# Start-up order of the constant loads on the sync queue, and the matmul order of the last head group on the tensor queue

A Trainium2 kernel in raw Bass for eight cores, reviewed for correctness before it was run.

## The reference

~~~python
import numpy as np
import jax
import jax.numpy as jnp
def _softmax(x, axis=-1):
    return jax.nn.softmax(x, axis=axis)
def _gelu(x):
    return jax.nn.gelu(x, approximate=True)
def _silu(x):
    return jax.nn.silu(x)
def _sigmoid(x):
    return jax.nn.sigmoid(x)
def _layernorm(x, axis=-1, eps=1e-5):
    m = jnp.mean(x, axis=axis, keepdims=True)
    v = jnp.var(x, axis=axis, keepdims=True)
    return (x - m) / jnp.sqrt(v + eps)
def _scatter_add(tgt, idx, src, axis=0):
    return tgt.at[idx].add(src)
def _segment_sum(src, seg, n):
    return jax.ops.segment_sum(src, seg, n)
kernel_name = 'mk_seq_postln_d1_jaxref_4096_a33fb0'
def setup_inputs(seed: int = 0):
    np.random.seed(seed)
    _w = jnp.asarray
    def _L0_attn_setup():
        import jax, jax.numpy as jnp
        import numpy as np
        BH = 32
        BW = 32
        key = jax.random.key(seed)
        k1, k2, k3, k4 = jax.random.split(key, 4)
        B, S, K, N = (2, 2048, 4096, 4096)
        data = jax.random.normal(k1, (B, S, K), dtype=jnp.float32)
        weight = jax.random.normal(k2, (N, K), dtype=jnp.float32) * 0.02
        bias = jax.random.normal(k3, (N,), dtype=jnp.float32) * 0.02
        Nb, Kb = (N // BH, K // BW)
        block_on = jax.random.uniform(k4, (Nb, Kb)) < 0.3
        mask = jnp.repeat(jnp.repeat(block_on, BH, axis=0), BW, axis=1).astype(jnp.int32)
        return {'data': data, 'mask': mask, 'weight': weight, 'bias': bias}
    _L0_attn_in = _L0_attn_setup()
    def _L0_ffn_setup():
        import jax, jax.numpy as jnp
        import numpy as np
        E = 8
        R = 16
        TOP_K = 2
        SCALING = 32.0 / 16.0
        D_IN = 4096
        D_OUT = 4096
        key = jax.random.key(seed)
        ks = jax.random.split(key, 6)
        x = jax.random.normal(ks[0], (4, 2048, D_IN), jnp.float32)
        Wb = jax.random.normal(ks[1], (D_OUT, D_IN), jnp.float32) * 0.02
        bias = jax.random.normal(ks[2], (D_OUT,), jnp.float32) * 0.02
        Wr = jax.random.normal(ks[3], (E, D_IN), jnp.float32) * 0.01
        A = jax.random.normal(ks[4], (E, R, D_IN), jnp.float32) * (1.0 / np.sqrt(D_IN))
        Bm = jax.random.normal(ks[5], (E, D_OUT, R), jnp.float32) * 0.01
        return {'x': x, 'Wb': Wb, 'bias': bias, 'Wr': Wr, 'A': A, 'Bm': Bm}
    _L0_ffn_in = _L0_ffn_setup()
    _d = {
        "L0_attn_data": _L0_attn_in["data"],
        "L0_attn_mask": _L0_attn_in["mask"],
        "L0_attn_weight": _L0_attn_in["weight"],
        "L0_attn_bias": _L0_attn_in["bias"],
        "L0_ffn_Wb": _L0_ffn_in["Wb"],
        "L0_ffn_bias": _L0_ffn_in["bias"],
        "L0_ffn_Wr": _L0_ffn_in["Wr"],
        "L0_ffn_A": _L0_ffn_in["A"],
        "L0_ffn_Bm": _L0_ffn_in["Bm"],
    }
    _x0 = _d["L0_attn_data"]
    _d["L0_attn_data"] = jax.random.normal(jax.random.fold_in(jax.random.key(seed), 1), (4, 4096, 4096), dtype=_x0.dtype)
    del _x0
    return _d
def reference(L0_attn_data, L0_attn_mask, L0_attn_weight, L0_attn_bias, L0_ffn_Wb, L0_ffn_bias, L0_ffn_Wr, L0_ffn_A, L0_ffn_Bm):
    def _L0_attn_ref(data, mask, weight, bias):
        import jax, jax.numpy as jnp
        import numpy as np
        BH = 32
        BW = 32
        N, K = weight.shape
        Nb, Kb = (N // BH, K // BW)
        bm = mask.reshape(Nb, BH, Kb, BW).sum(axis=(1, 3)) > 0
        wb = weight.reshape(Nb, BH, Kb, BW) * bm[:, None, :, None].astype(weight.dtype)
        w = wb.reshape(N, K)
        out = jnp.einsum('bsk,nk->bsn', data, w) + bias
        return out
    def _L0_ffn_ref(x, Wb, bias, Wr, A, Bm):
        import jax, jax.numpy as jnp
        import numpy as np
        E = 8
        R = 16
        TOP_K = 2
        SCALING = 32.0 / 16.0
        D_IN = 4096
        D_OUT = 4096
        xf = x.reshape(-1, x.shape[-1])
        T = xf.shape[0]
        logits = xf @ Wr.T
        probs = jax.nn.softmax(logits, axis=-1)
        topk_p, topk_i = jax.lax.top_k(probs, TOP_K)
        topk_p = topk_p / jnp.sum(topk_p, axis=-1, keepdims=True)
        w = jnp.zeros((T, E), xf.dtype).at[jnp.arange(T)[:, None], topk_i].add(topk_p)
        h = jnp.einsum('ti,eri->ter', xf, A)
        lora = jnp.einsum('ter,te,eor->to', h, w, Bm) * SCALING
        base = xf @ Wb.T + bias
        out = (base + lora).reshape(*x.shape[:-1], D_OUT)
        return out
    x = L0_attn_data
    x = _layernorm(x + _L0_attn_ref(x, L0_attn_mask, L0_attn_weight, L0_attn_bias), axis=-1)
    x = _layernorm(x + _L0_ffn_ref(x, L0_ffn_Wb, L0_ffn_bias, L0_ffn_Wr, L0_ffn_A, L0_ffn_Bm), axis=-1)
    return x
~~~

## The kernel before

This version passed the check below.

~~~python
import contextlib
import numpy as np
import ml_dtypes
import concourse.bass as bass
import concourse.mybir as mybir
from concourse.bass_utils import run_bass_kernel_spmd
F32 = mybir.dt.float32
BF16 = mybir.dt.bfloat16
I32 = mybir.dt.int32
AX = mybir.AxisListType.X
ALU = mybir.AluOpType
AF = mybir.ActivationFunctionType
BF = ml_dtypes.bfloat16
D = 4096
KT = D // 128
T = 2048
TW = 512
NTC = T // TW
E = 8
R = 16
ER = E * R
EPS = 1e-5
NCORES = 8
NW = 4
WT = KT + 1
NB = 4
NST = 4
NXR = 4
NSQ = 2
NO = 4
GRP = 4
def make_units():
    u = [(0, n, tc) for tc in range(4) for n in range(GRP)]
    u += [(0, n, tc) for n in range(GRP, KT - GRP) for tc in range(4)]
    u += [(0, n, tc) for tc in (0, 1) for n in range(KT - GRP, KT)]
    u += [(0, n, tc) for n in range(KT - GRP, KT) for tc in (2, 3)]
    u += [(1, n, tc) for tc in (0, 1) for n in range(GRP)]
    u += [(1, n, tc) for n in range(GRP, KT) for tc in (0, 1)]
    u += [(2, n, tc) for n in range(KT - GRP) for tc in (2, 3)]
    u += [(2, n, tc) for tc in (2, 3, 3) for n in range(KT - GRP, KT)]
    return u
UNITS = make_units()
NO_OF = {u: i + 1 for i, u in enumerate(UNITS)}
L1_UNITS = 128
STATS_AT = (117, 126, 137, 148, 195, 212)
STATS_KT = {126: 8, 212: 28}
SUM_AT = {4 * n - 4: n for n in range(GRP, KT - GRP)}
SUM_AT.update({107: KT - 4, 109: KT - 3, 111: KT - 2, 113: KT - 1})
CLEAR_AT = {4 * n - 2: n for n in range(GRP, KT - GRP)}
CLEAR_AT.update({108: KT - 4, 110: KT - 3, 112: KT - 2, 114: KT - 1})
LOW_RANK_AT = {165: 2, 172: 3}
NORM_AT = {}
for _p in range(16):
    NORM_AT.setdefault((118, 118, 118, 119, 119, 120, 120, 121, 121, 122, 122,
                        123, 123, 124, 124, 124)[_p], []).append((0, _p))
    NORM_AT.setdefault(138 + _p // 2, []).append((2, _p))
    NORM_AT.setdefault(149 + _p // 2, []).append((3, _p))
for _p in range(7):
    NORM_AT.setdefault((126, 126, 126, 127, 127, 128, 128)[_p], []
                       ).append((1, _p))
for _p in range(11, 16):
    NORM_AT.setdefault((129, 129, 129, 130, 130)[_p - 11], []).append((1, _p))
POOL_SUMS = [i for i in range(117, 137) if i not in (129, 133)]
L2A_END = 192
NUNITS = len(UNITS)
HALF = TW // 2
FIRST_HALF = range(252, 256)
SECOND_HALF = range(256, 260)
def span(i):
    if i in FIRST_HALF:
        return slice(0, HALF)
    if i in SECOND_HALF:
        return slice(HALF, TW)
    return slice(0, TW)
PARTS = ((0, 4), (4, 6), (6, 8))
GROUPS = 64
PART_AT = {254: (0, 0), 257: (24, 1)}
TURN_AT = {254: ((16, 0), (24, 1), (31, 2))}
for _u in range(255, 261):
    _g = 3 + 5 * (_u - 255)
    TURN_AT[_u] = tuple((3 + 6 * _k, _g + _k) for _k in range(5) if _g + _k < 32)
def tile_no(ph, n):
    return ph * KT + n
LAST_OF_TILE = {}
for _i, (_ph, _n, _tc) in enumerate(UNITS):
    LAST_OF_TILE[tile_no(_ph, _n)] = _i + 1
def build_program():
    nc = bass.Bass("TRN2", target_bir_lowering=False,
                   dynamic_dma_scratch_size=8192)
    def dram_in(name, shape, dt=F32):
        return nc.dram_tensor(name, shape, dt, kind="ExternalInput").ap()
    xk = dram_in("xk", [NTC, 8, 128, 4 * TW])
    mask = dram_in("mask", [KT, 128, 4096], I32)
    w0 = dram_in("w0", [KT, 128, KT * 128])
    wb = dram_in("wb", [KT, 128, WT * 128])
    ba = dram_in("ba", [128, KT])
    bf_ = dram_in("bf", [128, KT])
    wr = dram_in("wr", [128, KT * E])
    am = dram_in("am", [128, KT * ER])
    out = nc.dram_tensor("out", [2, KT, 128, TW], F32,
                         kind="ExternalOutput").ap()
    outt = nc.dram_tensor("outt", [8, 128, D], F32, kind="ExternalOutput").ap()
    rdr = nc.dram_tensor("rdr", [NTC, KT, 128, TW], BF16, kind="Internal").ap()
    udr = nc.dram_tensor("udr", [2, KT, 128, TW], BF16, kind="Internal").ap()
    identc = nc.inline_tensor(np.eye(128, dtype=BF), name="identc").ap()
    onesc = nc.inline_tensor(np.ones((128, 128), dtype=np.float32),
                             name="onesc").ap()
    selm = np.zeros((128, E), dtype=np.float32)
    for j in range(4):
        selm[32 * j:32 * j + E] = np.eye(E, dtype=np.float32)
    selc = nc.inline_tensor(selm, name="selc").ap()
    with contextlib.ExitStack() as st:
        sem = lambda name: st.enter_context(nc.semaphore(name))
        sbuf = lambda name, shape, dt: st.enter_context(
            nc.sbuf_tensor(name, shape, dt))
        psum = lambda name: st.enter_context(
            nc.psum_tensor(name, [128, 512], F32))
        X = sbuf("X", [128, NTC * KT * TW], BF16)
        wt = [sbuf(f"wt{i}", [128, WT * 128], BF16) for i in range(NW)]
        ovA = sbuf("ovA", [128, 4096], BF16)
        ovB = sbuf("ovB", [128, 4096], BF16)
        mstg = [ovA[:, i * 2048:(i + 1) * 2048] for i in range(2)]
        at = ovA[:, :]
        ostg = [ovA[:, i * 1024:(i + 1) * 1024].bitcast(F32) for i in range(NO)]
        xres = [ovB[:, i * TW:(i + 1) * TW] for i in range(NXR)]
        g_t = ovB[:, 0:2048]
        wx = ovB[:, 2048:2560]
        wnx = ovB[:, 2560:3072]
        stg = [sbuf(f"stg{i}", [128, TW], BF16) for i in range(NST)]
        S1 = sbuf("S1", [128, T], F32)
        S2 = sbuf("S2", [128, T], F32)
        sq = [sbuf(f"sq{i}", [128, TW], F32) for i in range(NSQ)]
        tmp = sbuf("tmp", [128, 2 * TW], F32)
        rstd = sbuf("rstd", [128, TW], F32)
        nmr = sbuf("nmr", [128, TW], F32)
        lgT = sbuf("lgT", [128, TW], F32)
        ident = sbuf("ident", [128, 128], BF16)
        onesf = sbuf("onesf", [128, 128], F32)
        sel = sbuf("sel", [128, E], F32)
        bat = sbuf("bat", [128, KT], F32)
        bft = sbuf("bft", [128, KT], F32)
        wrt = sbuf("wrt", [128, KT * E + 24], BF16)
        bs = sbuf("bs", [128, 4], F32)
        q = [sbuf(f"q{i}", [128, 4], F32) for i in range(2)]
        m1 = sbuf("m1", [128, 4], F32)
        dlt = sbuf("dlt", [128, 4 * E], F32)
        exr = sbuf("exr", [128, 4 * E], F32)
        lm = sbuf("lm", [128, 4 * E], F32)
        m2 = sbuf("m2", [128, 4], F32)
        msk = sbuf("msk", [128, 4 * E], F32)
        wv = sbuf("wv", [128, 4 * E], F32)
        smr = sbuf("smr", [128, 4], F32)
        rsr = sbuf("rsr", [128, 4], F32)
        wn = sbuf("wn", [128, 4 * E], BF16)
        mt = sbuf("mt", [128, 8], F32)
        vt = sbuf("vt", [128, 8], F32)
        rt = sbuf("rt", [128, 8], F32)
        nmt = sbuf("nmt", [128, 8], F32)
        pm = [psum(f"pm{i}") for i in range(NB)]
        ph_ = psum("ph")
        plog = psum("plog")
        pstA = psum("pstA")
        pstB = psum("pstB")
        HEAD = NTC * GRP
        side = [ph_, plog, pstA, pstB]
        def bank_of(i):
            if i < HEAD and (i // GRP) % 2:
                return side[i % NB]
            return pm[i % NB]
        def bank_user(i):
            return max(0, i - 7) if i < HEAD + NB else i - NB + 1
        def xt(tc, kt):
            o = (tc * KT + kt) * TW
            return X[:, o:o + TW]
        def fstage(g):
            tc, k = (2, 2, 0, 3)[g // 16], g % 16
            o = (tc * KT + 2 * k) * TW
            return X[:, o:o + 2 * TW].bitcast(F32)
        def xpiece(tc, p):
            o = (tc * KT + 4 * p) * TW
            return X[:, o:o + 4 * TW]
        s_x = [[sem(f"s_x{tc}_{p}") for p in range(8)] for tc in range(NTC)]
        s_r = [[sem(f"s_r{tc}_{p}") for p in range(8)] for tc in range(NTC)]
        s_w = [sem(f"s_w{i}") for i in range(NW)]
        s_mask = [sem(f"s_mask{i}") for i in range(2)]
        s_xres = [sem(f"s_xres{i}") for i in range(NXR)]
        s_spill = [sem(f"s_spill{i}") for i in range(NST)]
        s_urel = [sem(f"s_urel{i}") for i in range(NST)]
        s_out = [sem(f"s_out{i}") for i in range(NO)]
        s_at = sem("s_at")
        s_wr = sem("s_wr")
        s_const = [sem(f"s_const{i}") for i in range(5)]
        s_zero = sem("s_zero")
        s_mred = sem("s_mred")
        s_wm = sem("s_wm")
        s_unit = sem("s_unit")
        s_evict = sem("s_evict")
        s_s1 = sem("s_s1")
        s_sq = sem("s_sq")
        s_s2 = sem("s_s2")
        s_st = sem("s_st")
        s_msq = sem("s_msq")
        s_var = sem("s_var")
        s_ln = sem("s_ln")
        s_rstd = sem("s_rstd")
        s_x1 = sem("s_x1")
        s_h = sem("s_h")
        s_lg = sem("s_lg")
        s_lgc = sem("s_lgc")
        s_tok = sem("s_tok")
        s_dlt = sem("s_dlt")
        s_exp = sem("s_exp")
        s_wn = sem("s_wn")
        s_wexp = sem("s_wexp")
        s_wx = sem("s_wx")
        s_g = sem("s_g")
        s_fin = sem("s_fin")
        s_tr = sem("s_tr")
        s_fa = sem("s_fa")
        s_fv = sem("s_fv")
        s_nmt = sem("s_nmt")
        s_ot = [sem(f"s_ot{i}") for i in range(16)]
        s_v = sem("s_v")
        block = st.enter_context(nc.Block())
        tside = [ph_, pstA, pstB]
        tall = tside + pm
        def tbank(g):
            return tside[g % 3] if g < 32 else tall[(g - 32) % 7]
        @block.gpsimd
        def _(g):
            def load_mask(n):
                for h in range(2):
                    k = 2 * n + h
                    if k >= 2:
                        g.wait_ge(s_mred, k - 1)
                    g.dma_start(mstg[h], mask[n, :, h * 2048:(h + 1) * 2048]
                                ).then_inc(s_mask[h], 16)
            def load_w(ph, n):
                i = tile_no(ph, n)
                if i >= NW:
                    g.wait_ge(s_unit, LAST_OF_TILE[i - NW])
                if ph == 0:
                    g.dma_start(wt[i % NW][:, 0:KT * 128], w0[n, :, :]
                                ).then_inc(s_w[i % NW], 16)
                else:
                    g.dma_start(wt[i % NW][:, :], wb[n, :, :]
                                ).then_inc(s_w[i % NW], 16)
            def load_x(tc, p):
                g.dma_start(xpiece(tc, p), xk[tc, p, :, :]
                            ).then_inc(s_x[tc][p], 16)
            for n in (0, 1):
                load_mask(n)
                load_w(0, n)
            for p in range(3):
                load_x(0, p)
            for n in (2, 3):
                load_mask(n)
                load_w(0, n)
            for p in range(3, 8):
                load_x(0, p)
            for tc in (1, 2, 3):
                for p in range(8):
                    load_x(tc, p)
            for n in range(GRP, KT):
                load_mask(n)
                load_w(0, n)
            g.wait_ge(s_mred, 2 * KT)
            g.dma_start(at, am).then_inc(s_at, 16)
            g.wait_ge(s_zero, 1)
            g.dma_start(wrt[:, 0:KT * E], wr).then_inc(s_wr, 16)
            def sums(no):
                ph, n, tc = UNITS[no - 1]
                sl = slice(tc * TW, (tc + 1) * TW)
                g.wait_ge(s_evict, no)
                g.wait_ge(s_s1, no - 1)
                g.tensor_tensor(S1[:, sl], S1[:, sl],
                                stg[(no - 1) % NST][:, :], ALU.add
                                ).then_inc(s_s1, 1)
                g.wait_ge(s_sq, no)
                g.wait_ge(s_s2, no - 1)
                g.tensor_tensor(S2[:, sl], S2[:, sl],
                                sq[(no - 1) % NSQ][:, :], ALU.add
                                ).then_inc(s_s2, 1)
            done = 0
            for no in POOL_SUMS:
                while LAST_OF_TILE[KT + done - NW] < no:
                    load_w(1, done)
                    done += 1
                sums(no)
            for i in range(done, 2 * KT):
                load_w(1 + i // KT, i % KT)
        @block.sync
        def _(sy):
            sy.dma_start(bat[:, :], ba).then_inc(s_const[0], 16)
            sy.dma_start(bft[:, :], bf_).then_inc(s_const[1], 16)
            sy.dma_start(ident[:, :], identc).then_inc(s_const[2], 16)
            sy.dma_start(onesf[:, :], onesc).then_inc(s_const[3], 16)
            sy.dma_start(sel[:, :], selc).then_inc(s_const[4], 16)
            def reload(tc):
                sy.wait_ge(s_evict, NO_OF[(0, KT - 1, tc)])
                for p in range(8):
                    for kt in range(4 * p, 4 * p + 4):
                        i = NO_OF[(0, kt, tc)] - 1
                        sy.wait_ge(s_spill[i % NST], 16 * (i // NST + 1))
                    sy.dma_start(
                        xpiece(tc, p).rearrange("p (k t) -> p k t", t=TW),
                        rdr[tc, 4 * p:4 * p + 4, :, :].transpose([1, 0, 2])
                    ).then_inc(s_r[tc][p], 16)
            for i in range(L1_UNITS):
                _ph, n, tc = UNITS[i]
                if i >= NXR:
                    sy.wait_ge(s_evict, i - NXR + 1)
                if i % GRP == 0 and i < NTC * GRP:
                    for p in range(8):
                        sy.wait_ge(s_x[tc][p], 16)
                o = tc * KT * TW
                for b in range(4):
                    sy.dma_start(
                        xres[i % NXR][32 * b:32 * b + 32, :],
                        X[4 * n + b:4 * n + b + 1, o:o + KT * TW].rearrange(
                            "p (k t) -> p k t", t=TW)
                    ).then_inc(s_xres[i % NXR], 16)
                for c in range(2):
                    if i + 1 - NXR == NO_OF[(0, KT - 1, c)]:
                        reload(c)
            reload(2)
            reload(3)
            for k in range(64 + NST):
                if k < 64:
                    i = NO_OF[(1, k % KT, k // KT)] - 1
                    sy.wait_ge(s_spill[i % NST], 16 * (i // NST + 1))
                    if k >= NST:
                        sy.wait_ge(s_fin, k - NST + 1)
                    else:
                        sy.wait_ge(s_spill[k % NST], 16 * (L2A_END // NST))
                        sy.wait_ge(s_s1, L2A_END)
                        sy.wait_ge(s_sq, L2A_END)
                    sy.dma_start(stg[k % NST][:, :], udr[k // KT, k % KT, :, :]
                                 ).then_inc(s_urel[k % NST], 16)
                if k >= NST:
                    j = k - NST
                    sy.wait_ge(s_fin, j + 1)
                    sy.dma_start(out[j // KT, j % KT, :, :], ostg[j % NO]
                                 ).then_inc(s_out[j % NO], 16)
            for s in s_out:
                sy.wait_ge(s, 16 * 64 // NO)
            for g in range(GROUPS):
                sy.wait_ge((s_fa, s_fv)[g % 2], g // 2 + 1)
                b, q_ = g // 8, g % 8
                sy.dma_start(outt[b, :, q_ * TW:(q_ + 1) * TW], fstage(g)
                             ).then_inc(s_ot[g % 16], 16)
            for s in s_ot:
                sy.wait_ge(s, 16 * GROUPS // 16)
        @block.tensor
        def _(t):
            def stats(k, tc):
                last = NO_OF[(0 if k < 4 else 1 if tc < 2 else 2, KT - 1, tc)]
                t.wait_ge(s_s1, last)
                t.wait_ge(s_s2, last)
                if k == 0:
                    t.wait_ge(s_const[3], 16)
                elif k <= 4:
                    t.wait_ge(s_x1, 16 * k)
                else:
                    t.wait_ge(s_fin, KT * (k - 4))
                t.matmul(pstA[:, :], onesf[:, :], S1[:, tc * TW:(tc + 1) * TW],
                         start=True, stop=True)
                t.matmul(pstB[:, :], onesf[:, :], S2[:, tc * TW:(tc + 1) * TW],
                         start=True, stop=True).then_inc(s_st, 1)
            def low_rank(tc):
                if tc == 0:
                    t.wait_ge(s_at, 16)
                    t.wait_ge(s_wr, 16)
                else:
                    t.wait_ge(s_g, tc)
                for kt in range(KT):
                    if kt % 2 == 0:
                        t.wait_ge(s_x1, tc * 16 + kt // 2 + 1)
                    mm = t.matmul(ph_[:, :], at[:, kt * ER:(kt + 1) * ER],
                                  xt(tc, kt), start=(kt == 0),
                                  stop=(kt == KT - 1))
                mm.then_inc(s_h, 1)
                for kt in range(KT):
                    j = kt % 4
                    mm = t.matmul(plog[32 * j:32 * j + 32, :],
                                  wrt[:, kt * E:kt * E + 32], xt(tc, kt),
                                  start=(kt < 4), stop=(kt >= KT - 4))
                mm.then_inc(s_lg, 1)
            def by_token(tc):
                if tc == 0:
                    t.wait_ge(s_const[4], 16)
                t.wait_ge(s_lgc, tc + 1)
                for b in range(4):
                    mm = t.matmul(plog[:, b * E:(b + 1) * E],
                                  lgT[:, b * 128:(b + 1) * 128], sel[:, :],
                                  start=True, stop=True)
                mm.then_inc(s_tok, 1)
            def expand(tc):
                if tc == 0:
                    t.wait_ge(s_const[2], 16)
                t.wait_ge(s_wn, tc + 1)
                for b in range(4):
                    mm = t.matmul(plog[:, b * 128:(b + 1) * 128],
                                  wnx[:, b * ER:(b + 1) * ER], ident[:, :],
                                  start=True, stop=True)
                mm.then_inc(s_wexp, 1)
            def lora(i):
                ph, n, tc = UNITS[i]
                w = wt[tile_no(ph, n) % NW]
                sp = span(i)
                t.matmul(pm[i % NB][:, 0:sp.stop - sp.start],
                         w[:, KT * 128:(KT + 1) * 128],
                         g_t[:, tc * TW + sp.start:tc * TW + sp.stop],
                         start=False, stop=True).then_inc(s_unit, 1)
            def part_sums(j):
                last = (252, 256, 260)[j]
                t.wait_ge(s_s1, last)
                t.wait_ge(s_s2, last)
                lo, hi = PARTS[j]
                for b in range(lo, hi):
                    o = 2 * TW + b * 128
                    t.matmul(plog[:, b:b + 1], S1[:, o:o + 128], onesf[:, 0:1],
                             start=True, stop=True)
                    mm = t.matmul(plog[:, 8 + b:9 + b], S2[:, o:o + 128],
                                  onesf[:, 0:1], start=True, stop=True)
                mm.then_inc(s_st, 1)
            def turn(g):
                b, q_ = g // 8, g % 8
                if g < 3:
                    if g == 0:
                        t.wait_ge(s_fin, 64)
                        t.wait_ge(s_evict, 252)
                    last = None
                elif g < 32:
                    last = g - 3
                elif g < 35:
                    last = (30, 31, 29)[g - 32]
                elif g < 39:
                    t.wait_ge(s_evict, 257 + g - 35)
                    last = None
                else:
                    last = g - 7
                if g == 32:
                    t.wait_ge(s_evict, 256)
                if g == 48:
                    t.wait_ge(s_evict, 260)
                if last is not None:
                    t.wait_ge((s_fa, s_fv)[last % 2], last // 2 + 1)
                o = (b % 4) * 128
                for j in range(4):
                    mm = t.matmul(tbank(g)[:, j * 128:(j + 1) * 128],
                                  xt(b // 4, 4 * q_ + j)[:, o:o + 128],
                                  ident[:, :], start=True, stop=True)
                mm.then_inc(s_tr, 1)
            for tc in range(NTC):
                for p in range(8):
                    t.wait_ge(s_x[tc][p], 16)
                    for n in range(GRP):
                        i = tc * GRP + n
                        if p == 0:
                            t.wait_ge(s_wm, n + 1)
                            if bank_user(i):
                                t.wait_ge(s_evict, bank_user(i))
                        for kt in range(4 * p, 4 * p + 4):
                            mm = t.matmul(
                                bank_of(i)[:, :],
                                wt[n][:, kt * 128:(kt + 1) * 128],
                                xt(tc, kt), start=(kt == 0),
                                stop=(kt == KT - 1))
                        if p == 7:
                            mm.then_inc(s_unit, 1)
            routed = None
            for i, (ph, n, tc) in enumerate(UNITS):
                if i < HEAD:
                    continue
                slot = tile_no(ph, n) % NW
                w = wt[slot]
                if ph == 1 and n == 0:
                    low_rank(tc)
                    routed = (tc, i)
                if i in LOW_RANK_AT:
                    low_rank(LOW_RANK_AT[i])
                    routed = (LOW_RANK_AT[i], i)
                if ph == 0:
                    t.wait_ge(s_wm, n + 1)
                else:
                    t.wait_ge(s_w[slot], 16 * (tile_no(ph, n) // NW + 1))
                t.wait_ge(s_evict, bank_user(i))
                bank = bank_of(i)
                for kt in range(KT):
                    sp = span(i)
                    mm = t.matmul(bank[:, 0:sp.stop - sp.start],
                                  w[:, kt * 128:(kt + 1) * 128],
                                  xt(tc, kt)[:, sp], start=(kt == 0),
                                  stop=(ph == 0 and kt == KT - 1))
                    if routed and i == routed[1] and kt == 16:
                        by_token(routed[0])
                    if routed and i == routed[1] + 1 and kt == 8:
                        expand(routed[0])
                    if i + 1 in STATS_AT and kt == STATS_KT.get(i + 1, 16):
                        k = STATS_AT.index(i + 1)
                        stats(k, k % 4)
                    if i + 1 in PART_AT and kt == PART_AT[i + 1][0]:
                        part_sums(PART_AT[i + 1][1])
                    for at_kt, g in TURN_AT.get(i + 1, ()):
                        if kt == at_kt:
                            turn(g)
                if ph == 0:
                    mm.then_inc(s_unit, 1)
                elif ph == 1 and n == 0:
                    pass
                elif ph == 1 and n == 1 and routed[1] == i - 1:
                    t.wait_ge(s_g, tc + 1)
                    lora(i - 1)
                    lora(i)
                else:
                    if (ph, n) == (2, 0):
                        t.wait_ge(s_g, tc + 1)
                    lora(i)
            for g in range(32, 37):
                turn(g)
            part_sums(2)
            for g in range(37, GROUPS):
                turn(g)
        @block.vector
        def _(v):
            vn = [0]
            def step(inst):
                inst.then_inc(s_v, 1)
                vn[0] += 1
                v.wait_ge(s_v, vn[0])
            def sum_mask(n):
                for h in range(2):
                    v.wait_ge(s_mask[h], 16 * (n + 1))
                    v.tensor_reduce(
                        bs[:, 2 * h:2 * h + 2].unsqueeze(2),
                        mstg[h].rearrange("p (b e) -> p b e", e=1024),
                        AX, ALU.add).then_inc(s_mred, 1)
                v.wait_ge(s_mred, 2 * n + 2)
                step(v.tensor_scalar(q[n % 2][:, :], bs[:, :], 0.0, None,
                                     ALU.is_gt))
            def clear_weights(n):
                slot = n % NW
                v.wait_ge(s_w[slot], 16 * (n // NW + 1))
                w = wt[slot][:, 0:KT * 128].rearrange("p (k m) -> p k m", m=128)
                for b in range(4):
                    wsl = w[:, :, b * 32:(b + 1) * 32]
                    mm = v.tensor_scalar(wsl, wsl, q[n % 2][:, b:b + 1], None,
                                         ALU.mult)
                    if b < 3:
                        mm.then_inc(s_v, 1)
                        vn[0] += 1
                    else:
                        v.wait_ge(s_v, vn[0])
                        mm.then_inc(s_wm, 1)
            def evict(i):
                ph, n, tc = UNITS[i]
                sp = span(i)
                bank = bank_of(i)[:, 0:sp.stop - sp.start]
                sqr = sq[i % NSQ][:, 0:sp.stop - sp.start]
                v.wait_ge(s_unit, i + 1)
                if ph == 2:
                    dst = xt(tc - 2, n)[:, sp]
                else:
                    dst = stg[i % NST][:, :]
                    if i >= NST:
                        v.wait_ge(s_s1, i - NST + 1)
                        v.wait_ge(s_sq, i - NST + 1)
                        v.wait_ge(s_spill[i % NST], 16 * (i // NST))
                if ph == 0:
                    v.wait_ge(s_xres[i % NXR], 64 * (i // NXR + 1))
                    v.scalar_tensor_tensor(
                        dst, bank, bat[:, n:n + 1], xres[i % NXR],
                        ALU.add, ALU.add).then_inc(s_evict, 1)
                else:
                    v.scalar_tensor_tensor(
                        dst, bank, bft[:, n:n + 1], xt(tc, n)[:, sp],
                        ALU.add, ALU.add).then_inc(s_evict, 1)
                sl = slice(tc * TW + sp.start, tc * TW + sp.stop)
                if i + 1 in POOL_SUMS:
                    return
                v.wait_ge(s_evict, i + 1)
                v.wait_ge(s_s1, i)
                if n == 0:
                    v.tensor_copy(S1[:, sl], dst).then_inc(s_s1, 1)
                else:
                    v.tensor_tensor(S1[:, sl], S1[:, sl], dst,
                                    ALU.add).then_inc(s_s1, 1)
                v.wait_ge(s_sq, i + 1)
                v.wait_ge(s_s2, i)
                if n == 0:
                    v.tensor_copy(S2[:, sl], sqr).then_inc(s_s2, 1)
                else:
                    v.tensor_tensor(S2[:, sl], S2[:, sl], sqr,
                                    ALU.add).then_inc(s_s2, 1)
            def moments(k):
                v.wait_ge(s_msq, k + 1)
                step(v.scalar_tensor_tensor(rstd[:, :], pstB[:, :], 1.0 / D,
                                            nmr[:, :], ALU.mult,
                                            ALU.subtract))
                v.tensor_scalar(rstd[:, :], rstd[:, :], 0.0, EPS,
                                ALU.max, ALU.add).then_inc(s_var, 1)
                v.wait_ge(s_rstd, k + 1)
                step(v.scalar_tensor_tensor(pstA[:, :], pstA[:, :], 1.0 / D,
                                            rstd[:, :], ALU.mult, ALU.mult))
            def normalise(tc, p):
                if p % 2 == 0:
                    v.wait_ge(s_r[tc][p // 2], 16)
                o = (tc * KT + 2 * p) * TW
                xs = X[:, o:o + 2 * TW].rearrange("p (k t) -> p k t", t=TW)
                ts = tmp[:, :].rearrange("p (k t) -> p k t", t=TW)
                step(v.tensor_tensor(
                    ts, xs,
                    pstB[:, :].unsqueeze(1).broadcast_to([128, 2, TW]),
                    ALU.mult))
                v.tensor_tensor(
                    xs, ts, pstA[:, :].unsqueeze(1).broadcast_to([128, 2, TW]),
                    ALU.subtract).then_inc(s_x1, 1)
                v.wait_ge(s_x1, tc * 16 + p + 1)
            def copy_logits(tc):
                v.wait_ge(s_lg, tc + 1)
                if tc:
                    v.wait_ge(s_tok, tc)
                v.tensor_copy(lgT[:, :], plog[:, :]).then_inc(s_lgc, 1)
            def route(tc):
                v.wait_ge(s_tok, tc + 1)
                lg = plog[:, 0:4 * E].rearrange("p (b e) -> p b e", e=E)
                d3 = dlt[:, :].rearrange("p (b e) -> p b e", e=E)
                lm3 = lm[:, :].rearrange("p (b e) -> p b e", e=E)
                wv3 = wv[:, :].rearrange("p (b e) -> p b e", e=E)
                wide = lambda a: a[:, :].unsqueeze(2).broadcast_to([128, 4, E])
                step(v.reduce_max(m1[:, :].unsqueeze(2), lg, axis=AX))
                v.tensor_tensor(d3, lg, wide(m1), ALU.subtract
                                ).then_inc(s_dlt, 1)
                v.wait_ge(s_dlt, tc + 1)
                step(v.tensor_scalar(lm[:, :], dlt[:, :], 0.0, -1e30,
                                     ALU.is_ge, ALU.mult))
                step(v.tensor_tensor(lm[:, :], lm[:, :], dlt[:, :], ALU.add))
                step(v.reduce_max(m2[:, :].unsqueeze(2), lm3, axis=AX))
                step(v.tensor_tensor(
                    msk[:, :].rearrange("p (b e) -> p b e", e=E), d3, wide(m2),
                    ALU.is_ge))
                v.wait_ge(s_exp, tc + 1)
                step(v.tensor_tensor(wv[:, :], exr[:, :], msk[:, :], ALU.mult))
                step(v.reduce_sum(smr[:, :].unsqueeze(2), wv3, axis=AX))
                step(v.reciprocal(rsr[:, :], smr[:, :]))
                step(v.scalar_tensor_tensor(
                    wn[:, :].rearrange("p (b e) -> p b e", e=E), wv3, 2.0,
                    wide(rsr), ALU.mult, ALU.mult))
                if tc:
                    v.wait_ge(s_wexp, tc)
                v.tensor_copy(
                    wnx.rearrange("p (c r) -> p c r", r=R),
                    wn[:, :].unsqueeze(2).broadcast_to([128, 4 * E, R])
                ).then_inc(s_wn, 1)
            def weigh(tc):
                v.wait_ge(s_wx, tc + 1)
                v.wait_ge(s_h, tc + 1)
                v.tensor_tensor(g_t[:, tc * TW:(tc + 1) * TW], ph_[:, :], wx,
                                ALU.mult).then_inc(s_g, 1)
            def final(j):
                v.wait_ge(s_urel[j % NST], 16 * (j // NST + 1))
                src = stg[j % NST][:, :]
                dst = ostg[j % NO]
                if j == 0:
                    v.wait_ge(s_h, 4)
                if j >= NO:
                    v.wait_ge(s_out[j % NO], 16 * (j // NO))
                step(v.tensor_tensor(dst, src, pstB[:, :], ALU.mult))
                v.tensor_tensor(dst, dst, pstA[:, :],
                                ALU.subtract).then_inc(s_fin, 1)
            def part_moments(j):
                lo, hi = PARTS[j]
                v.wait_ge(s_st, 7 + j)
                step(v.tensor_scalar(mt[:, lo:hi], plog[:, lo:hi], 1.0 / D,
                                     None, ALU.mult))
                step(v.tensor_tensor(nmt[:, lo:hi], mt[:, lo:hi], mt[:, lo:hi],
                                     ALU.mult))
                step(v.scalar_tensor_tensor(vt[:, lo:hi], plog[:, 8 + lo:8 + hi],
                                            1.0 / D, nmt[:, lo:hi], ALU.mult,
                                            ALU.subtract))
                v.tensor_scalar(vt[:, lo:hi], vt[:, lo:hi], 0.0, EPS,
                                ALU.max, ALU.add).then_inc(s_var, 1)
                v.wait_ge(s_rstd, 7 + j)
                v.scalar_tensor_tensor(nmt[:, lo:hi], mt[:, lo:hi], -1.0,
                                       rt[:, lo:hi], ALU.mult, ALU.mult
                                       ).then_inc(s_nmt, 1)
            def finish(g):
                b = g // 8
                v.wait_ge(s_nmt, 1 if b < 4 else 2 if b < 6 else 3)
                v.wait_ge(s_tr, g + 1)
                if 16 <= g < 32:
                    v.wait_ge(s_ot[g % 16], 16)
                v.tensor_scalar(fstage(g), tbank(g)[:, :], rt[:, b:b + 1],
                                nmt[:, b:b + 1], ALU.mult, ALU.add
                                ).then_inc(s_fv, 1)
            v.memset(wrt[:, KT * E:KT * E + 24], 0.0).then_inc(s_zero, 1)
            v.wait_ge(s_const[0], 16)
            v.wait_ge(s_const[1], 16)
            fin = 0
            for i, (ph, n, tc) in enumerate(UNITS):
                no = i + 1
                if i == 0:
                    for j in range(GRP):
                        sum_mask(j)
                        clear_weights(j)
                if ph == 1 and n == 0 and tc == 0:
                    normalise(1, 7)
                    copy_logits(0)
                    normalise(1, 8)
                    route(0)
                    normalise(1, 9)
                    weigh(0)
                    normalise(1, 10)
                if ph == 1 and n == 0 and tc == 1:
                    copy_logits(1)
                    route(1)
                    weigh(1)
                if i in LOW_RANK_AT:
                    copy_logits(LOW_RANK_AT[i])
                    route(LOW_RANK_AT[i])
                    weigh(LOW_RANK_AT[i])
                if no in STATS_AT:
                    moments(STATS_AT.index(no))
                if no == 254:
                    part_moments(0)
                if no == 258:
                    part_moments(1)
                for _kt, g in TURN_AT.get(no, ()):
                    if g % 2:
                        finish(g)
                evict(i)
                if no in SUM_AT:
                    sum_mask(SUM_AT[no])
                if no in CLEAR_AT:
                    clear_weights(CLEAR_AT[no])
                for q_ in NORM_AT.get(no, ()):
                    normalise(*q_)
                if 196 <= no <= 211 or 213 <= no <= 228:
                    final(fin)
                    final(fin + 1)
                    fin += 2
                if no == 260:
                    finish(33)
            part_moments(2)
            for g in range(35, GROUPS, 2):
                finish(g)
        @block.scalar
        def _(sc):
            from concourse.hw_specs import get_activation_tables
            for idx, (nm, funcs) in enumerate(
                    get_activation_tables(nc.m.arch).items()):
                if nm == "natural_log_exp_and_others":
                    sc.add_instruction(mybir.InstLoadActFuncSet(
                        name=nc.get_next_instruction_name(),
                        act_func_set_id=idx, ins=[], outs=[]))
                    break
            def deviation(k):
                sc.wait_ge(s_st, k + 1)
                sc.activation(nmr[:, :], pstA[:, :], AF.Square, scale=1.0 / D
                              ).then_inc(s_msq, 1)
                sc.wait_ge(s_var, k + 1)
                sc.activation(nmr[:, :], rstd[:, :], AF.Ln).then_inc(s_ln, 1)
                sc.wait_ge(s_ln, k + 1)
                sc.activation(pstB[:, :], nmr[:, :], AF.Exp, scale=-0.5)
                sc.activation(rstd[:, :], nmr[:, :], AF.Exp, scale=-0.5
                              ).then_inc(s_rstd, 1)
            def part_deviation(j):
                lo, hi = PARTS[j]
                sc.wait_ge(s_var, 7 + j)
                sc.activation(rt[:, lo:hi], vt[:, lo:hi], AF.Ln
                              ).then_inc(s_ln, 1)
                sc.wait_ge(s_ln, 7 + j)
                sc.activation(rt[:, lo:hi], rt[:, lo:hi], AF.Exp, scale=-0.5
                              ).then_inc(s_rstd, 1)
            def finish(g):
                b = g // 8
                sc.wait_ge(s_nmt, 1 if b < 4 else 2 if b < 6 else 3)
                sc.wait_ge(s_tr, g + 1)
                if 16 <= g < 32:
                    sc.wait_ge(s_ot[g % 16], 16)
                sc.activation(fstage(g), tbank(g)[:, :], AF.Identity,
                              scale=rt[:, b:b + 1], bias=nmt[:, b:b + 1]
                              ).then_inc(s_fa, 1)
            def exponentials(tc):
                sc.wait_ge(s_dlt, tc + 1)
                sc.activation(exr[:, :], dlt[:, :], AF.Exp).then_inc(s_exp, 1)
                sc.wait_ge(s_wexp, tc + 1)
                if tc:
                    sc.wait_ge(s_g, tc)
                sc.activation(wx, plog[:, :], AF.Copy).then_inc(s_wx, 1)
            for i, (ph, n, tc) in enumerate(UNITS):
                no = i + 1
                if ph == 1 and n == 0:
                    exponentials(tc)
                if i in LOW_RANK_AT:
                    exponentials(LOW_RANK_AT[i])
                if no in STATS_AT:
                    deviation(STATS_AT.index(no))
                if no == 254:
                    part_deviation(0)
                if no == 258:
                    part_deviation(1)
                for _kt, g in TURN_AT.get(no, ()):
                    if g % 2 == 0:
                        finish(g)
                sp = span(i)
                src = xt(tc - 2, n)[:, sp] if ph == 2 else stg[i % NST][:, :]
                sc.wait_ge(s_evict, no)
                if i >= NSQ:
                    sc.wait_ge(s_s2, i - NSQ + 1)
                sc.activation(sq[i % NSQ][:, 0:sp.stop - sp.start], src,
                              AF.Square).then_inc(s_sq, 1)
                if ph == 0:
                    sc.dma_start(rdr[tc, n, :, :], src
                                 ).then_inc(s_spill[i % NST], 16)
                if no == 260:
                    finish(32)
                    finish(34)
                if ph == 1:
                    sc.dma_start(udr[tc, n, :, :], src
                                 ).then_inc(s_spill[i % NST], 16)
            part_deviation(2)
            for g in range(36, GROUPS, 2):
                finish(g)
    return nc
def kernel(L0_attn_data, L0_attn_mask, L0_attn_weight, L0_attn_bias,
           L0_ffn_Wb, L0_ffn_bias, L0_ffn_Wr, L0_ffn_A, L0_ffn_Bm):
    f32 = lambda a: np.asarray(a, dtype=np.float32)
    cont = np.ascontiguousarray
    x = f32(L0_attn_data).reshape(NCORES, NTC, TW, D)
    w0 = f32(L0_attn_weight).reshape(KT, 128, 128, 32).transpose(0, 2, 3, 1)
    mask = np.asarray(L0_attn_mask, dtype=np.int32).reshape(
        KT, 4, 32, 128, 32).transpose(0, 3, 1, 2, 4)
    wb = f32(L0_ffn_Wb).reshape(KT, 128, KT, 128).transpose(0, 3, 2, 1)
    bm = f32(L0_ffn_Bm).reshape(E, KT, 128, R).transpose(1, 0, 3, 2)
    wb = np.concatenate([wb, bm.reshape(KT, ER, 1, 128)], axis=2)
    common = {
        "mask": cont(mask.reshape(KT, 128, 4096)),
        "w0": cont(w0.reshape(KT, 128, KT * 128)),
        "wb": cont(wb.reshape(KT, 128, WT * 128)),
        "ba": cont(f32(L0_attn_bias).reshape(KT, 128).T),
        "bf": cont(f32(L0_ffn_bias).reshape(KT, 128).T),
        "wr": cont(f32(L0_ffn_Wr).reshape(E, KT, 128).transpose(2, 1, 0)
                   .reshape(128, KT * E)),
        "am": cont(f32(L0_ffn_A).reshape(ER, KT, 128).transpose(2, 1, 0)
                   .reshape(128, KT * ER)),
    }
    in_maps = []
    for c in range(NCORES):
        m = dict(common)
        xc = x[c]
        m["xk"] = cont(xc.reshape(NTC, TW, 128, 8, 4).transpose(0, 3, 2, 4, 1)
                       .reshape(NTC, 8, 128, 4 * TW))
        in_maps.append(m)
    nc = build_program()
    res = run_bass_kernel_spmd(nc, in_maps, core_ids=list(range(NCORES)))
    shards = [np.concatenate(
        [np.asarray(r["out"]).transpose(0, 3, 1, 2).reshape(2 * TW, D),
         np.asarray(r["outt"]).reshape(2 * TW, D)], axis=0)
        for r in res.results]
    full = np.concatenate(shards, axis=0)
    return full.reshape(L0_attn_data.shape[0], L0_attn_data.shape[1], D)
~~~

## The change

The change tunes the start of the kernel. The sync queue now holds its constant and residual loads until the first two weight tiles are masked, so that the first mask and weight transfers have the DMA engines to themselves. On the tensor queue the last token chunk of the head (`tc == 3`) is no longer swept with all four weight tiles interleaved. It runs tiles 0 and 1 together, then 2, then 3, so that units 13 and 14 finish earlier, their weight slots are released for tiles 4 and 5 sooner, and eviction is spread out.

~~~diff
--- before.py
+++ after.py
@@ -290,8 +290,9 @@
             for i in range(done, 2 * KT):
                 load_w(1 + i // KT, i % KT)
         @block.sync
         def _(sy):
+            sy.wait_ge(s_wm, 2)
             sy.dma_start(bat[:, :], ba).then_inc(s_const[0], 16)
             sy.dma_start(bft[:, :], bf_).then_inc(s_const[1], 16)
             sy.dma_start(ident[:, :], identc).then_inc(s_const[2], 16)
             sy.dma_start(onesf[:, :], onesc).then_inc(s_const[3], 16)
@@ -452,24 +453,26 @@
                                   xt(b // 4, 4 * q_ + j)[:, o:o + 128],
                                   ident[:, :], start=True, stop=True)
                 mm.then_inc(s_tr, 1)
             for tc in range(NTC):
-                for p in range(8):
-                    t.wait_ge(s_x[tc][p], 16)
-                    for n in range(GRP):
-                        i = tc * GRP + n
-                        if p == 0:
-                            t.wait_ge(s_wm, n + 1)
-                            if bank_user(i):
-                                t.wait_ge(s_evict, bank_user(i))
-                        for kt in range(4 * p, 4 * p + 4):
-                            mm = t.matmul(
-                                bank_of(i)[:, :],
-                                wt[n][:, kt * 128:(kt + 1) * 128],
-                                xt(tc, kt), start=(kt == 0),
-                                stop=(kt == KT - 1))
-                        if p == 7:
-                            mm.then_inc(s_unit, 1)
+                for part in (((0, 1, 2, 3),) if tc < 3 else ((0, 1), (2,), (3,))):
+                    for p in range(8):
+                        if 0 in part:
+                            t.wait_ge(s_x[tc][p], 16)
+                        for n in part:
+                            i = tc * GRP + n
+                            if p == 0:
+                                t.wait_ge(s_wm, n + 1)
+                                if bank_user(i):
+                                    t.wait_ge(s_evict, bank_user(i))
+                            for kt in range(4 * p, 4 * p + 4):
+                                mm = t.matmul(
+                                    bank_of(i)[:, :],
+                                    wt[n][:, kt * 128:(kt + 1) * 128],
+                                    xt(tc, kt), start=(kt == 0),
+                                    stop=(kt == KT - 1))
+                            if p == 7:
+                                mm.then_inc(s_unit, 1)
             routed = None
             for i, (ph, n, tc) in enumerate(UNITS):
                 if i < HEAD:
                     continue
~~~

## The check

The check is the build for the chip, then a run in the instruction-level simulator with its race detector on. The run must end, and the outputs must be finite and agree with the reference within bounds. The ways it can end:

A. it passes
B. a data race: two accesses to the same memory (SBUF, PSUM or DRAM) that nothing orders, a PSUM bank conflict among them
C. a semaphore race: a wait that different increments can meet, or an increment or clear that is not ordered with a wait and can change what the wait sees
D. deadlock or hang: instructions wait on each other for ever, whether the build finds the cycle, the simulator stops, or the run times out
E. NaN or inf turns up in an output or on the way
F. wrong values: finite, but they differ from the reference by more than the check allows
G. a read of memory that was never written or still holds another tile's data, or an access out of bounds
H. the build refuses the kernel: no space, an operand or instruction that the hardware rules do not allow, or a check of the builder such as low-precision accumulation
I. the chip stops the program with an error

## The review, before the run

**Sync queue, new first instruction (greatest risk).** `sy.wait_ge(s_wm, 2)` now stands before all five constant loads.

- `s_wm` has one producer in the whole program: `mm.then_inc(s_wm, 1)` at the end of `clear_weights`, on the vector queue. Reaching 2 needs `clear_weights(0)` and `clear_weights(1)`.
- Those calls sit in the unit loop under `if i == 0:`. Ahead of that loop the vector queue executes `v.wait_ge(s_const[0], 16)` and `v.wait_ge(s_const[1], 16)`.
- `s_const[0]` and `s_const[1]` are raised only by `sy.dma_start(bat[:, :], ba).then_inc(s_const[0], 16)` and the `bft` load after it. Both are now behind the new wait.

So sync waits for `s_wm >= 2` with `s_wm` at 0. Vector waits for `s_const[0] >= 16` with it at 0. Each holds the only increment the other needs. The diff leaves the vector block alone, so its waits were not moved down to the first `evict`, where `bat` is first read. The cycle depends on no timing.

**What the other queues do meanwhile.**
- gpsimd: `load_mask(0)` issues k = 0 and 1 without a wait, and `load_w(0, 0)` issues. `load_mask(1)` has k = 2 and stops at `g.wait_ge(s_mred, k - 1)`, since `s_mred` is 0 until `sum_mask(0)` runs. No `load_x` is ever issued.
- tensor: stops at `t.wait_ge(s_x[tc][p], 16)` for (0, 0).
- scalar: loads its table, then stops at `sc.wait_ge(s_evict, no)` with no = 1.
- vector: finishes only the memset of the tail of `wrt`.

All five queues are blocked after three input DMAs, a table load and one memset. The Trainium skill's "Debugging Trainium Hangs" lists an unsatisfiable set of semaphore waits as a first kernel-level cause of a hang, and that is the case here.

**Could another fault show first?** The work that does run writes `mstg[0]`, `mstg[1]`, `wt[0]` and the tail of `wrt`, which are disjoint. No matmul, eviction or output store is reached, so there is no race, NaN or wrong value to report before the stall. The new wait adds no tensor operand that the build could refuse.

**Head reordering on the tensor queue, judged by itself.**
- Units: for tc = 3 the parts (0, 1), (2), (3) still finish n in order 0, 1, 2, 3. The `s_unit` increments 13, 14, 15, 16 keep their meaning, with one per unit at `p == 7`. Safe.
- Inputs: `if 0 in part` waits for all eight `s_x[3][p]` in the first part, and later parts follow in the same queue. Safe.
- Banks: units 12 to 15 use `side`, last used by units 4 to 7. `bank_user(i)` is i - 7, giving evict counts 5 to 8, still awaited before the first matmul of each unit. Safe.
- Accumulation: each unit owns a whole bank, starts at `kt == 0` and stops at `kt == KT - 1`. Interleaving tiles 0 and 1 touches two banks. Safe.
- Weight slots: `load_w(0, 4)` waits for `s_unit` 13, which fires on the last read of `wt[0]`. Slots 1 to 3 wait for 14, 15 and 16 in the same way. Safe.
- Vector waits for tile 4 in `clear_weights(4)` after unit 14. Units 15 and 16 on the tensor queue need only evict counts 7 and 8, so no new cycle appears there.

**Layouts and numerics.** Shapes, dtypes and K order within each sum are unchanged.

**Least trust.** `sy.wait_ge(s_wm, 2)` set against `v.wait_ge(s_const[0], 16)`. No other line closes this suspicion; every increment of both semaphores was traced.

Chances: A 1%, B 1%, C 1%, D 95%, E 0%, F 1%, G 0%, H 1%, I 0%.
Forecast: D.

## The result

The version deadlocked.

~~~text
DeadlockException: Deadlock detected!
simulate(): machine quiescent with 5 timeline(s) still parked — deadlock:
  core 0 I-11565: parked on SemWait { wait: SyncWait { sync_type: semaphore, id: 188, ant_name: Some("s_const0"), wait_mode: sem_ge_imm, wait_value: Some(16), wait_reg: None }, receive_overhead_ns: 11 }
  core 0 I-15549: parked on SemWait { wait: SyncWait { sync_type: semaphore, id: 197, ant_name: Some("s_evict"), wait_mode: sem_ge_imm, wait_value: Some(1), wait_reg: None }, receive_overhead_ns: 4 }
  core 0 I-1822: parked on SemWait { wait: SyncWait { sync_type: semaphore, id: 100, ant_name: Some("s_x0_0"), wait_mode: sem_ge_imm, wait_value: Some(16), wait_reg: None }, receive_overhead_ns: 12 }
  core 0 I-49: parked on SemWait { wait: SyncWait { sync_type: semaphore, id: 194, ant_name: Some("s_mred"), wait_mode: sem_ge_imm, wait_value: Some(1), wait_reg: None }, receive_overhead_ns: 8 }
  core 0 I-506: parked on SemWait { wait: SyncWait { sync_type: semaphore, id: 195, ant_name: Some("s_wm"), wait_mode: sem_ge_imm, wait_value: Some(2), wait_reg: None }, receive_overhead_ns: 0 }
  Core 0: DVE waits for SP, SP waits for DVE.
  Core 0: DVE is stuck at I-11565 (EventSemaphore, just before kernel.py:538): s_const0 (Sem188) is 0 and must be >= 16. SP I-507 (DMACopy, kernel.py:295) would add 16, but comes 1 instruction after I-506, where SP is stuck.
  Core 0: SP is stuck at I-506 (EventSemaphore, just before kernel.py:295): s_wm (Sem195) is 0 and must be >= 2. DVE I-11578 (TensorScalarPtr, kernel.py:551) would add 1, but comes 13 instructions after I-11565, where DVE is stuck; 31 more instructions would add to it.
  Core 0: PE is stuck at I-1822 (EventSemaphore, just before kernel.py:468): s_x0_0 (Sem100) is 0 and must be >= 16. PL I-54 (DMACopy, kernel.py:249) would add 16, but comes 5 instructions after I-49, where PL is stuck.
  Core 0: ACT is stuck at I-15549 (EventSemaphore, just before kernel.py:815): s_evict (Sem197) is 0 and must be >= 1. DVE I-11621 (TensorScalarPtr, kernel.py:575) would add 1, but comes 56 instructions after I-11565, where DVE is stuck; 259 more instructions would add to it.
  Core 0: PL is stuck at I-49 (EventSemaphore, just before kernel.py:236): s_mred (Sem194) is 0 and must be >= 1. DVE I-11568 (TensorReduce, kernel.py:538) would add 1, but comes 3 instructions after I-11565, where DVE is stuck; 63 more instructions would add to it.
~~~

## The repair

A later version passed the same check. Against the failing version:

~~~diff
--- before.py
+++ after.py
@@ -698,8 +698,6 @@
                                 nmt[:, b:b + 1], ALU.mult, ALU.add
                                 ).then_inc(s_fv, 1)
             v.memset(wrt[:, KT * E:KT * E + 24], 0.0).then_inc(s_zero, 1)
-            v.wait_ge(s_const[0], 16)
-            v.wait_ge(s_const[1], 16)
             fin = 0
             for i, (ph, n, tc) in enumerate(UNITS):
                 no = i + 1
@@ -707,6 +705,8 @@
                     for j in range(GRP):
                         sum_mask(j)
                         clear_weights(j)
+                    v.wait_ge(s_const[0], 16)
+                    v.wait_ge(s_const[1], 16)
                 if ph == 1 and n == 0 and tc == 0:
                     normalise(1, 7)
                     copy_logits(0)
~~~

## Which parts matter

Each of these was run through the same check:

- only the part of the repair at lines 701 to 702 (from `v.wait_ge(s_const[0], 16)`) of the failing version: passed the check
- only the part of the repair at lines 710 to 710 (from `if ph == 1 and n == 0 and tc == 0:`) of the failing version: deadlocked, as before

## Why

The change puts `sy.wait_ge(s_wm, 2)` in front of everything else on the sync queue. The vector block already had two waits that depend on what now stands behind that line.

Code order on the two queues:

- Sync: first `sy.wait_ge(s_wm, 2)`, then `sy.dma_start(bat[:, :], ba).then_inc(s_const[0], 16)`, then the `bft` load that raises `s_const[1]`.
- Vector: first the memset of the tail of `wrt`, then `v.wait_ge(s_const[0], 16)` and `v.wait_ge(s_const[1], 16)`. The unit loop follows, where `if i == 0:` calls `sum_mask(j)` and `clear_weights(j)` for j = 0 to 3.

`s_wm` is raised only by `mm.then_inc(s_wm, 1)` in `clear_weights`, once per weight tile. Reaching 2 takes `clear_weights(0)` and `clear_weights(1)`, and both come after the vector waits. `s_const[0]` is raised only by the `bat` load, which comes after the sync wait. Sync therefore waits for vector and vector for sync, both semaphores stay at 0, and no timing can change that.

The message gives the same distances. SP's increment of `s_const0` "comes 1 instruction after I-506, where SP is stuck". DVE's first increment of `s_wm` "comes 13 instructions after I-11565". The "31 more instructions" bring the increments to 32, one for each of the KT = 32 tiles.

The other three queues are victims:

- PL issues `load_mask(0)` and `load_w(0, 0)`. It then stops in `load_mask(1)` at k = 2, on `g.wait_ge(s_mred, k - 1)`, because `sum_mask(0)` never runs.
- PE stops at `s_x0_0`, because the first `load_x` lies behind that stop.
- ACT stops at `s_evict` for 1, because no unit is evicted.

The repair removes the two vector waits from before the loop and puts them after the four `clear_weights` calls. The runs of the parts separate these. Removing the early waits alone passed the check. Adding the later waits alone, with the early ones kept, deadlocked as before. The removal is therefore the cure: vector can run `sum_mask` and `clear_weights`, which wait only on `s_mask`, `s_w`, `s_mred` and vector's own `s_v`, none of them raised by sync. `s_wm` then reaches 2 and sync goes on.

The two added waits have no part in breaking the cycle. They keep an explicit order between the loads of `bat` and `bft` and the evictions that read `bat[:, n:n+1]` and `bft[:, n:n+1]`. They cannot close the cycle again, because the four instructions that raise `s_wm` to 4 now stand before them on the vector queue.

The new order of the `tc == 3` matmuls has nothing to do with the fault. The repair leaves it in place, and both the full repair and the removal alone passed with it.

The evidence does not settle why the removal alone raises no race over `bat`. With it, no vector line waits on `s_const[0]`. The nearest wait is `v.wait_ge(s_xres[i % NXR], 64 * (i // NXR + 1))` before the first eviction, fed by DMAs that sync issues after the `bat` load. Whether the detector takes that wait as ordering the load, or misses the pair, is not shown. The Trainium skill's "DMA: Bandwidth & Descriptors" says that DMAs of one issuing engine need not complete in issue order and that sharing a queue does not replace a wait on the first DMA's own semaphore. Deleting the new sync wait instead would also break the cycle by the code; with the matmul reordering kept, that is not run.

## On a chip

The hang would also occur on a chip: the cycle is in the program order of two engines that meet only through semaphores, and each needs an increment that stands behind the other's wait. This rests on the code and on the skill page "Debugging Trainium Hangs", which names unsatisfiable semaphore waits as a cause of kernel hangs. No run on a chip is shown.

## The review in hindsight

The review was right in both letter and cause. The deciding step was to list every producer of the newly awaited semaphore ("`s_wm` has one producer in the whole program") and then read what the vector queue runs before that producer. That led to `v.wait_ge(s_const[0], 16)` and back to the sync loads behind the new wait.

Its stopping places for all five queues match the five parked waits: `s_wm` for 2, `s_const0` for 16, `s_mred` for 1, `s_x0_0` for 16 and `s_evict` for 1. It also remarked that the vector waits "were not moved down to the first `evict`", which is where the later version puts them.

Its clearance of the matmul reordering is borne out, since the passing versions keep that code. No real flaw appears.

## What to carry to other kernels

When a wait is put at the head of a queue, list every increment of that semaphore and read all the waits that stand before it on the producing queue. If one of those waits can be met only by an instruction now behind the new wait, and the new wait cannot be met without the increments behind it, the two queues wait for each other for ever. A wait for a constant placed early, far from its first reader, makes such cycles easy to create. Here, taking the early waits out of the producer's path was the part that cured it, while adding later copies and keeping the early ones still deadlocked. Removal alone leaves vector with no wait on the semaphores of the `bat` and `bft` loads; keep a wait on each load's own semaphore before its first reader, as the full repair does.
